# A change to a kernel

A Trainium2 kernel in raw Bass. Each change is traced through the code before it is run; then its result is given, and at the end why.

## The inputs

From the reference program:

~~~python
kernel_name = 'mk_lm_tower_d1_tok_ids1024_r4_292143'
~~~

The reference program's inputs, by name, type and shape:

~~~text
x: int32 [16, 512]
L0_tok_emb0: float32 [5000, 256]
L0_tok_emb1: float32 [5000, 64]
L0_tok_emb2: float32 [40000, 16]
L0_tok_emb3: float32 [217735, 4]
L0_tok_proj0: float32 [256, 256]
L0_tok_proj1: float32 [256, 64]
L0_tok_proj2: float32 [256, 16]
L0_tok_proj3: float32 [256, 4]
L0_attn_nu_log: float32 [256]
L0_attn_theta_log: float32 [256]
L0_attn_B_re: float32 [256, 256]
L0_attn_B_im: float32 [256, 256]
L0_attn_C_re: float32 [256, 256]
L0_attn_C_im: float32 [256, 256]
L0_attn_D_skip: float32 [256]
L0_ffn_clip_x: float32 [1]
L0_ffn_clip_down: float32 [1]
L0_ffn_w_gate: float32 [704, 256]
L0_ffn_w_up: float32 [704, 256]
L0_ffn_w_down: float32 [256, 704]
~~~

## The kernel

This version passes the check below. Parts that the changes do not touch are left out, as marked.

~~~python
from contextlib import ExitStack
import concourse.bass as bass
from concourse import mybir
F32 = mybir.dt.float32
F16 = mybir.dt.float16
BF16 = mybir.dt.bfloat16
I32 = mybir.dt.int32
ALU = mybir.AluOpType
ACT = mybir.ActivationFunctionType
AX = mybir.AxisListType
ALLMAX = bass.bass_isa.ReduceOp.max
P = 128
EPS = 1e-5
QMAX = 127.0
CUTS = (0, 5000, 10000, 50000, 267735)
ROUND = 12582912.0
B_SCALE = 16.0
TAU = 8
LOG2E = 1.4426950408889634
LN2_HI, LN2_LO = 0.693359375, -2.12194440054690583e-4
TWO_PI_HI, TWO_PI_LO = 6.28125, 1.9353071795864769e-3
EXP_C = (1 / 5040, 1 / 720, 1 / 120, 1 / 24, 1 / 6, 0.5, 1.0)
SIN_C = (1 / 362880, -1 / 5040, 1 / 120, -1 / 6)
COS_C = (-1 / 3628800, 1 / 40320, -1 / 720, 1 / 24, -0.5)
def first(n):
    return isinstance(n, int) and n == 0
def lm_tower(nc, x, tables, first_unit, proj, nu_log, theta_log, B_re, B_im, C_re, C_im, D_skip,
             clip_x, clip_down, w_gate, w_up, w_down, out, spill):
    NSEQ, T = x.shape
    D, NH, FF = proj[0].shape[0], nu_log.shape[0], w_gate.shape[0]
    NG, J = NSEQ // 4, T // TAU
    NS = NG * TAU
    NT = 2 * NS
    WID = [p.shape[1] for p in proj]
    KE = sum(WID)
    FC = -(-FF // P)
    NU = NS // 4
    HU = 11 * 512
    assert J == 64 and D == 256 and NH == 256 and sum(WID) == 340 and FF == 5 * P + 64
    with ExitStack() as ctx:
        def sb(name, shape, dt=F32):
            return ctx.enter_context(nc.sbuf_tensor(name, shape, dt))
        arena = sb("arena", [P, 52736])
        def at(start, n, dt=F32):
            v = arena[:, start:start + n]
            return v if dt == F32 else v.bitcast(dt)
        WORK = NU * HU
        Hid = at(0, WORK).rearrange("p (u c t) -> p u c t", c=11, t=512)
        Res = at(WORK - NT * D, NT * D).rearrange("p (n q d) -> p n q d", q=2, d=D)
        Bhi = at(0, 4096, F16).rearrange("p (t k m) -> p t k m", k=2, m=512)
# ... lines 51 to 56 left out
        V = at(14336, 1024).rearrange("p (c r w) -> p c r w", c=2, r=2)
# ... lines 58 to 66 left out
        PT = at(WORK + 3072, 768).rearrange("p (k d) -> p k d", k=3)
# ... lines 68 to 72 left out
        LATE = WORK + 6656
        Mask = at(LATE, 256).rearrange("p (i n) -> p i n", i=4)
        Idx = at(LATE + 256, NT, I32)
        FT = at(LATE + 320, 256).rearrange("p (c r j) -> p c r j", c=2, r=2)
# ... lines 77 to 88 left out
        WT = [at(WORK + 768 * i, 768, BF16).rearrange("p (k i) -> p k i", k=2) for i in range(2)]
        DT = at(WORK + 1536, 768, BF16).rearrange("p (c h) -> p c h", c=FC)
        Z = at(WORK + 2304, 1024).rearrange("p (i d) -> p i d", d=D)
# ... lines 92 to 98 left out
        Ring = [at(WORK + s, 512).rearrange("p (q d) -> p q d", q=2) for s in (5120, 6144, 6656, 7168)]
        Yt = [at(WORK + 512 * i, 512).rearrange("p (q d) -> p q d", q=2) for i in range(3)]
        YtOf = (Yt[0], Yt[1], Yt[0], Yt[2])
        SrowQ = Srow.rearrange("p (o d) -> p o d", o=1).to_broadcast([P, 2, D])
        assert WORK + 7680 == 52736
        idf = sb("idf", [P, P])
        idb = sb("idb", [P, P], BF16)
        RP = sb("RP", [P, 2, TAU])
        SC = sb("SC", [P, 48])
        TMP = at(WORK + 3840, 128)
        LN = at(LATE + 576, 32)
        MM = at(LATE + 640, 2 * NT).rearrange("p (i n) -> p i n", i=2)
# ... lines 111 to 113 left out
        CHK = 5
        def cols(a, n=1):
            return SC[:, a:a + n]
        ARG, E1, AMAX, AMAXA, HMAX, HMAXA = cols(0, 6), cols(6, 6), cols(12), cols(13), cols(14), cols(15)
        SIGX, SIGH = cols(16), cols(17)
        SX, INVX, SH, INVH = cols(18), cols(19), cols(20), cols(21)
        C1, S1, GAM = cols(22, 2), cols(24, 2), cols(26, 2)
        SWD, INVD = cols(28, 2), cols(30, 2)
        EPSC = cols(32)
        HM = sb("HM", [P, 5 * NU])
        SW = sb("SW", [P, 2, FC])
        INVW = sb("INVW", [P, 2, FC])
        psE = ctx.enter_context(nc.psum_tensor("psE", [P, 2, 512], F32))
        psH = ctx.enter_context(nc.psum_tensor("psH", [P, 2, D], F32))
        psX = ctx.enter_context(nc.psum_tensor("psX", [P, 2, 256], F32))
        psB = ctx.enter_context(nc.psum_tensor("psB", [P, 2, 512], F32))
        psC = ctx.enter_context(nc.psum_tensor("psC", [P, 2, 512], F32))
        JOBS = [(0, c) for c in range(5)] + [(None, 5)] + [(1, c) for c in range(5)]
        POOLED = (1, 7)
        NJ, NV = len(JOBS), len(JOBS) - len(POOLED)
        def chunk(j):
            e, c = JOBS[j]
            return 10 if c == 5 else 5 * e + c
        def made(u, j):
            return u * NV + len([i for i in range(j + 1) if i not in POOLED])
        def before(u, j, skip=()):
            for i in range(j - 3, -1, -3):
                if i not in skip:
                    return u, i
            last = [i for i in range(NJ) if i % 3 == j % 3 and i not in skip][-1]
            return None if first(u) else (u - 1, last)
        SilP = at(LATE + 512, 512)
        GateP = [psE[:, 0, :], psE[:, 1, :], psC[:, 0, :]]
        UpP = [psB[:, 0, :], psB[:, 1, :], psC[:, 1, :]]
        YP = [psH[:, :, :], psX[:, :, :]] + [q[:, 0, :].rearrange("p (q d) -> p q d", q=2) for q in (psE, psB)]
        WP = [[psE[:, k, :].bitcast(BF16) for k in range(2)],
              [q[:, :, :].rearrange("p q d -> p (q d)").bitcast(BF16) for q in (psH, psX)]]
        s = {name: ctx.enter_context(nc.semaphore(name)) for name in (
# ... lines 152 to 156 left out
            "w_scaled w_scaling w_int w_ps w_sb var2_ready sd2_ready "
            "amax amax_all x_scale zq zclip x_int xqT_ps xq gate_ps up_ps silu hidden "
            "hmax hmax_all h_scale ones_ready diag_ready srow_ps "
            "up_kept pooled hz hclip hq y_ps y_sb y_copied y_scaled y_added").split()}
        gathered = [ctx.enter_context(nc.semaphore(f"gathered{i}")) for i in range(3)]
        h1_in = [ctx.enter_context(nc.semaphore(f"h1_in{i}")) for i in range(4)]
        stored = [ctx.enter_context(nc.semaphore(f"stored{i}")) for i in range(4)]
        block = ctx.enter_context(nc.Block())
        @block.sync
        def _(sp):
# ... lines 167 to 178 left out
                sp.dma_start(Praw[:, :, k:k + w], p.rearrange("(m p) k -> p m k", p=P)).then_inc(s["proj_in"], 16)
                k += w
            for r, m in ((0, B_re), (1, B_im)):
                sp.dma_start(V[:, :, r, :], m.rearrange("(c p) d -> p c d", p=P)).then_inc(s["B_in"], 16)
            for r, m in ((0, C_re), (1, C_im)):
                sp.dma_start(Craw[:, r, :, :], m.rearrange("(m p) h -> p m h", p=P)).then_inc(s["C_in"], 16)
            sp.dma_start(Drow, D_skip.rearrange("(o n) -> o n", o=1).to_broadcast([P, D])).then_inc(s["D_in"], 16)
            def spill_steps(first, count):
                with sp.Fori(first, first + count) as n:
                    sp.wait_ge(s["h1_kept"], n + 2)
                    sp.dma_start(spill[:, bass.ds(n, 1), :],
                                 Res[:, bass.ds(n, 1), :, :].rearrange("p n q d -> p n (q d)")
                                 ).then_inc(s["spilled"], 16)
            def raw_weights(i, w, there):
                sp.dma_start(Wraw[i][:, 0:5, :], w[0:5 * P, :].rearrange("(r p) k -> p r k", p=P)).then_inc(there, 16)
                for e in range(2):
                    sp.dma_start(Wraw[i][64 * e:64 * e + 64, 5, :], w[5 * P:FF, :]).then_inc(there, 16)
            spill_steps(0, NS - 2 * TAU)
            sp.wait_ge(s["u_ps"], 2 * (NS - 5))
            sp.dma_start(Draw, w_down.rearrange("(m p) i -> p m i", p=P)).then_inc(s["wraw_in"], 16)
            raw_weights(0, w_gate, s["wraw_in"])
            spill_steps(NS - 2 * TAU, 3)
            sp.wait_ge(s["u_ps"], 2 * (NS - 2))
            raw_weights(1, w_up, s["wup_in"])
            spill_steps(NS - 2 * TAU + 3, 2 * TAU - 3)
            sp.wait_ge(s["spilled"], 16 * NS)
            sp.wait_ge(s["h_scale"], 1)
            outv = out.rearrange("(g q b) t d -> g q (b t) d", q=2, b=2).rearrange("g q (p t) d -> g t p q d", t=TAU)
            def load(n, i):
                sp.dma_start(Ring[i].rearrange("p (o q) d -> p o (q d)", o=1), spill[:, bass.ds(n, 1), :]
                             ).then_inc(h1_in[i], 16)
            for i in range(3):
                load(i, i)
            def store_steps(g, last):
                for t in range(TAU):
                    i = t % 4
                    sp.wait_ge(s["y_added"], g * TAU + (t + 1))
                    sp.dma_start(outv[g, t], Ring[i]
                                 ).then_inc(stored[i], 16)
                    if last and t + 3 >= TAU:
                        continue
                    j = (t + 3) % 4
                    if t == 0 and not isinstance(g, int):
                        sp.wait_ge(stored[j], g * 32)
                    elif t or g:
                        sp.wait_ge(stored[j], g * 32 + 16 * ((t + 3) // 4))
                    load(g * TAU + (t + 3), j)
            store_steps(0, False)
            with sp.Fori(1, NG - 1) as g:
                store_steps(g, False)
            store_steps(NG - 1, True)
            for i in range(4):
                sp.wait_ge(stored[i], 16 * NS // 4)
        @block.gpsimd
        def _(pool):
            pool.memset(idf[:, :], 0.0).then_inc(s["ident"], 1)
            pool.wait_ge(s["ident"], 1)
            pool.affine_select(out=idf[:, :], in_=idf[:, :], compare_op=ALU.not_equal, fill=1.0, base=0,
                               pattern=[[-1, P]], channel_multiplier=1).then_inc(s["ident"], 1)
            pool.wait_ge(s["ident"], 2)
            pool.tensor_copy(idb[:, :], idf[:, :]).then_inc(s["ident"], 1)
            pool.memset(EPSC, EPS).then_inc(s["ident"], 1)
            pool.memset(Emb[:, :, KE:384], 0.0).then_inc(s["filled"], 1)
            pool.memset(Car, 0.0).then_inc(s["filled"], 1)
            pool.memset(Loc[:, :, 0, :], 0.0).then_inc(s["filled"], 1)
            pool.memset(A8, 0.0).then_inc(s["filled"], 1)
            def gather(n):
                g, t = divmod(n, TAU)
                if n >= 3:
                    pool.wait_ge(s["masked"], n - 2)
                for q in range(2):
                    c = (2 * g + q) * TAU + t
                    pool.indirect_dma_start(Gat[:, n % 3, q, :], None, tables,
                                            bass.IndirectOffsetOnAxis(ap=Idx[:, c:c + 1], axis=0)
                                            ).then_inc(gathered[n % 3], 16)
            def mask(n):
                g, t = divmod(n, TAU)
                pool.wait_ge(gathered[n % 3], 32 * (n // 3 + 1))
                if n:
                    pool.wait_ge(s["emb_ps"], n)
                k = 0
                for i, w in enumerate(WID):
                    m = Mask[:, i, :].rearrange("p (g t) -> p g t", t=TAU)[:, 2 * g:2 * g + 2, t:t + 1]
                    last = pool.tensor_tensor(Emb[:, :, k:k + w], Gat[:, n % 3, :, 0:w],
                                              m.to_broadcast([P, 2, w]), ALU.mult)
                    k += w
                last.then_inc(s["masked"], 1)
            def residual(n):
                pool.wait_ge(s["x_ready"], n + 1)
                pool.tensor_tensor(Res[:, n, :, :], Xn,
                                   Drow.rearrange("p (o d) -> p o d", o=1).to_broadcast([P, 2, D]),
                                   ALU.mult).then_inc(s["skip_term"], 1)
                pool.wait_ge(s["skip_term"], n + 1)
                pool.tensor_tensor(Res[:, n, :, :], Res[:, n, :, :], Hin, ALU.add).then_inc(s["res_ready"], 1)
            pool.wait_ge(s["index_ready"], 1)
            for n in range(3):
                gather(n)
            for n in range(2):
                mask(n)
                gather(n + 3)
            mask(2)
            gather(5)
            pool.wait_ge(s["D_in"], 16)
            for n in range(NS):
                residual(n)
                if n + 3 < NS:
                    mask(n + 3)
                if n + 6 < NS:
                    gather(n + 6)
            pool.wait_ge(s["amax"], 1)
            pool.partition_all_reduce(AMAXA, AMAX, P, ALLMAX).then_inc(s["amax_all"], 1)
            def product(u, e):
                pool.wait_ge(s["up_kept"], u * 2 + (e + 1))
                h = Hid[:, u, chunk(POOLED[e]), :]
                pool.tensor_tensor(h, h, SilP, ALU.mult).then_inc(s["pooled"], 1)
            with pool.Fori(0, NU) as u:
                for e in range(2):
                    product(u, e)
            pool.wait_ge(s["hmax"], 1)
            pool.partition_all_reduce(HMAXA, HMAX, P, ALLMAX).then_inc(s["hmax_all"], 1)
            with pool.Fori(0, NG) as g:
                for t in range(TAU):
                    i = t % 4
                    pool.wait_ge(h1_in[i], g * 32 + 16 * (t // 4 + 1))
                    if t % 2:
                        pool.wait_ge(s["y_copied"], g * (TAU // 2) + (t // 2 + 1))
                        pool.tensor_tensor(YtOf[i], YtOf[i], SrowQ, ALU.mult).then_inc(s["y_scaled"], 1)
                        pool.wait_ge(s["y_scaled"], g * (TAU // 2) + (t // 2 + 1))
                    else:
                        pool.wait_ge(s["y_sb"], g * (TAU // 2) + (t // 2 + 1))
                    pool.tensor_tensor(Ring[i], Ring[i], YtOf[i], ALU.add).then_inc(s["y_added"], 1)
        @block.scalar
        def _(act):
            act.wait_ge(s["projT_ps"], 1)
            act.activation(PT[:, 0:2, :], psC[:, 0, :].rearrange("p (k d) -> p k d", k=2), ACT.Copy
                           ).then_inc(s["projT_sb"], 1)
            act.activation(TMP[:, 44:45], idf[:, 0:1], ACT.Copy).then_inc(s["h1_kept"], 1)
            act.activation(PT[0:KE - 256, 2, :], psC[0:KE - 256, 1, 0:D], ACT.Copy).then_inc(s["projT_sb"], 1)
            act.wait_ge(s["gamma_sq"], 1)
            act.activation(TMP[:, 0:2], GAM, ACT.Sqrt).then_inc(s["gamma_rt"], 1)
            def embT(n):
                act.wait_ge(s["emb_ps"], n + 1)
                if not first(n):
                    act.wait_ge(s["h_ps"], n)
                act.activation(EmbT, psE[:, :, 0:384], ACT.Copy).then_inc(s["emb_sb"], 1)
            def statistics(n):
                act.wait_ge(s["h_ps"], n + 1)
                if not first(n):
                    act.wait_ge(s["res_ready"], n)
                for q in range(2):
                    last = act.activation(Hin[:, q, :], psH[:, q, :], ACT.Copy, accum_out=LN[:, q:q + 1])
                last.then_inc(s["h_sb"], 1)
                act.wait_ge(s["h_sb"], n + 1)
                act.activation(LN[:, 2:4], LN[:, 0:2], ACT.Copy, scale=-1 / D).then_inc(s["mean1"], 1)
                act.wait_ge(s["mean1"], n + 1)
                if not first(n):
                    act.wait_ge(s["xT_ps"], n)
                for q in range(2):
                    last = act.activation(Xn[:, q, :], Hin[:, q, :], ACT.Square, bias=LN[:, 2 + q:3 + q],
                                          accum_out=LN[:, 4 + q:5 + q])
                last.then_inc(s["var_ready"], 1)
                act.wait_ge(s["var_ready"], n + 1)
                act.activation(LN[:, 6:8], LN[:, 4:6], ACT.Sqrt, scale=1 / D, bias=EPSC).then_inc(s["sd_ready"], 1)
            def normed(n):
                act.wait_ge(s["ln_ready"], n + 1)
                for q in range(2):
                    last = act.activation(Xn[:, q, :], Hin[:, q, :], ACT.Identity, scale=LN[:, 8 + q:9 + q],
                                          bias=LN[:, 10 + q:11 + q])
                last.then_inc(s["x_ready"], 1)
            def x_high(n):
                act.wait_ge(s["xT_ps"], n + 1)
                if not first(n):
                    act.wait_ge(s["u_ps"], 2 * n)
                act.activation(Xhi, psX[:, :, :], ACT.Copy).then_inc(s["x_hi"], 1)
            def put_away(n, src=Hout):
                act.wait_ge(s["h1"], n + 2)
                for q in range(2):
                    last = act.activation(Res[:, n, q, :], src[:, q, :], ACT.Copy, accum_out=LN[:, 12 + q:13 + q])
                last.then_inc(s["sum2"], 1)
                act.wait_ge(s["sum2"], n + 1)
                act.activation(NM2[:, bass.ds(n * 2, 2)], LN[:, 12:14], ACT.Copy, scale=-1 / D)
                act.activation(LN[:, 14:16], LN[:, 12:14], ACT.Copy, scale=-1 / D).then_inc(s["mean2"], 1)
                act.wait_ge(s["mean2"], n + 1)
                for q in range(2):
                    last = act.activation(Junk[q], src[:, q, :], ACT.Square, bias=LN[:, 14 + q:15 + q],
                                          accum_out=LN[:, 16 + q:17 + q])
                last.then_inc(s["h1_kept"], 1)
                act.wait_ge(s["h1_kept"], n + 2)
                act.activation(SQ2[:, bass.ds(n * 2, 2)], LN[:, 16:18], ACT.Copy).then_inc(s["stat2"], 1)
            def step(n, keeps):
                statistics(n + 2)
                embT(n + 3)
                normed(n + 2)
                if keeps:
                    put_away(n - TAU - 1)
                x_high(n + 1)
            act.wait_ge(s["ident"], 4)
            def turn(t):
                act.wait_ge(s["turned"], t + 1)
                for c in range(2):
                    for r in range(2):
                        last = act.activation(Tv[:, c, r, :], V[:, c, 1 - r, :], ACT.Copy, scale=S1[:, c:c + 1])
                last.then_inc(s["turn_terms"], 1)
            def b_high(t):
                act.wait_ge(s["BT_ps"], t + 1)
                act.activation(Bhi[:, t, :, :], psC[:, :, :], ACT.Copy).then_inc(s["B_hi"], 1)
            def turn_c(t):
                act.wait_ge(s["C_turned"], t + 1)
                for c in range(2):
                    for r in range(2):
                        last = act.activation(Tc[:, c, r, :], Ct[:, t, c, 1 - r, :], ACT.Copy, scale=S1[:, c:c + 1])
                last.then_inc(s["C_terms"], 1)
# ... lines 391 to 406 left out
            with act.Fori(0, TAU - 1) as t:
                turn_c(t)
                step(t + TAU + 1, True)
            with act.Fori(2 * TAU, NS - 3) as n:
                step(n, True)
            statistics(NS - 1)
            normed(NS - 1)
# ... lines 414 to 440 left out
            def normed2(k, i):
                if i == 0 and not first(k):
                    act.wait_ge(s["x_int"], k)
                c = k * 4 + i
                act.activation(Z[:, i, :], Res[:, 2 * k + i // 2, i % 2, :], ACT.Identity,
                               scale=A2[:, bass.ds(c, 1)], bias=B2[:, bass.ds(c, 1)]).then_inc(s["zq"], 1)
            def x_ints(k, e):
                act.wait_ge(s["xqT_ps"], k + 1)
                act.activation(Xq[e], psX[:, :, :].bitcast(BF16), ACT.Copy).then_inc(s["xq"], 1)
            def gates(u, more):
                for j, (e, c) in enumerate(JOBS):
# ... lines 452 to 455 left out
                    elif before(u, j, POOLED):
                        act.wait_ge(s["hidden"], made(*before(u, j, POOLED)))
                    act.activation(SilP if j in POOLED else Sil[j % 3], GateP[j % 3], ACT.Silu, scale=SW[:, 0, c:c + 1]
                                   ).then_inc(s["silu"], 1)
                    if j in POOLED:
                        act.wait_ge(s["up_ps"], u * NJ + (j + 1))
                        act.activation(Hid[:, u, chunk(j), :], UpP[j % 3], ACT.Copy, scale=SW[:, 1, c:c + 1]
                                       ).then_inc(s["up_kept"], 1)
                    half, i = (0, j) if j < 5 else (1, j - 6)
# ... lines 465 to 474 left out
            gates(0, 2)
            with act.Fori(1, NU - 1) as u:
                gates(u, 2)
            gates(NU - 1, 0)
            act.wait_ge(s["h_scale"], 1)
            def scaled(u, i):
                a, b = ((10, 11), (0, 5), (5, 10))[i]
                act.activation(Hid[:, u, a:b, :], Hid[:, u, a:b, :], ACT.Copy, scale=INVH).then_inc(s["hz"], 1)
            def copied(u, i):
                act.wait_ge(s["y_ps"], u * 4 + (i + 1))
                if not first(u):
                    act.wait_ge(s["y_added"], u * 4 + (i - 3))
                act.activation(YtOf[i], YP[i], ACT.Copy).then_inc(s["y_copied"], 1)
# ... lines 488 to 490 left out
            def unit(u, more):
                copied(u, 1)
                if more:
                    scaled(u + 2, 0)
                    scaled(u + 2, 1)
                copied(u, 3)
                if more:
                    scaled(u + 2, 2)
            unit(0, True)
            with act.Fori(1, NU - 2) as u:
                unit(u, True)
            for u in range(NU - 2, NU):
                unit(u, False)
        @block.vector
        def _(dve):
            links = [0]
            def link(ins):
                links[0] += 1
                ins.then_inc(s["chain"], 1)
                dve.wait_ge(s["chain"], links[0])
            def ts(*a):
                link(dve.tensor_scalar(*a))
            def tt(*a):
                link(dve.tensor_tensor(*a))
            def stt(*a):
                link(dve.scalar_tensor_tensor(*a))
            def exponential(dst, src, n):
                a, r, q = TMP[:, 0:n], TMP[:, 8:8 + n], TMP[:, 16:16 + n]
                ts(r, src, -87.0, 88.0, ALU.max, ALU.min)
                ts(a, r, LOG2E, ROUND, ALU.mult, ALU.add)
                ts(a, a, -ROUND, None, ALU.add)
# ... lines 522 to 529 left out
            dve.wait_ge(s["ids_in"], 32)
            link(dve.tensor_copy(Idf, Ids))
            for i, cut in enumerate(CUTS):
                last = dve.tensor_scalar(Ge[:, i, :], Idf, float(cut), None, ALU.is_ge)
            link(last)
            link(dve.tensor_tensor(Mask, Ge[:, 0:4, :], Ge[:, 1:5, :], ALU.subtract))
            link(dve.memset(Off, 0.0))
            for i, w in enumerate(WID):
                ts(Term, Idf, float(w // 4), float(first_unit[i] - CUTS[i] * (w // 4)), ALU.mult, ALU.add)
# ... lines 539 to 544 left out
            ts(E1[:, 4:6], E1[:, 4:6], 1.0, None, ALU.add)
            link(dve.reciprocal(SC[:, 16:18], E1[:, 4:6]))
            ts(ARG[:, 0:2], E1[:, 0:2], -1.0, None, ALU.mult)
            ts(ARG[:, 4:6], E1[:, 0:2], -2.0, None, ALU.mult)
            th, a, t, t2 = E1[:, 2:4], TMP[:, 32:34], TMP[:, 34:36], TMP[:, 36:38]
            qs, qc = TMP[:, 38:40], TMP[:, 40:42]
            xa, xr, xq = TMP[:, 0:6], TMP[:, 8:14], TMP[:, 16:22]
            dve.tensor_scalar(xr, ARG, -87.0, 88.0, ALU.max, ALU.min)
            ts(a, th, 1 / (TWO_PI_HI + TWO_PI_LO), ROUND, ALU.mult, ALU.add)
            dve.tensor_scalar(xa, xr, LOG2E, ROUND, ALU.mult, ALU.add)
# ... lines 555 to 579 left out
            dve.tensor_scalar(C1, qs, -2.0, 1.0, ALU.mult, ALU.add)
            stt(TMP[:, 24:30], xq, 1.0, xa, ALU.add, ALU.mult)
            dve.tensor_copy(RP[:, :, 0], TMP[:, 24:26])
            ts(GAM, TMP[:, 28:30], -1.0, 1.0, ALU.mult, ALU.add)
            ts(GAM, GAM, EPS, None, ALU.add)
            dve.memset(TMP[:, 30:31], 0.0).then_inc(s["gamma_sq"], 1)
            def double(re, im, q):
                dve.tensor_tensor(q, im, im, ALU.mult)
                stt(im, im, 2.0, re, ALU.mult, ALU.mult)
                ts(re, q, -2.0, 1.0, ALU.mult, ALU.add)
            double(C1, S1, qs)
            dve.wait_ge(s["gamma_rt"], 1)
            link(dve.reciprocal(TMP[:, 2:4], TMP[:, 0:2]))
            tt(TMP[:, 2:4], TMP[:, 2:4], GAM, ALU.mult)
            tt(TMP[:, 2:4], TMP[:, 2:4], TMP[:, 0:2], ALU.add)
            ts(GAM, TMP[:, 2:4], 0.5 / B_SCALE, None, ALU.mult)
            dve.wait_ge(s["B_in"], 32)
            dve.tensor_scalar(V[:, :, :, :], V[:, :, :, :], B_SCALE, None, ALU.mult).then_inc(s["turned"], 1)
# ... lines 598 to 603 left out
            LNK = 4
            def layernorm(n):
                base = [0]
                def link_ln(ins):
                    base[0] += 1
                    ins.then_inc(s["ln_chain"], 1)
                    dve.wait_ge(s["ln_chain"], n * LNK + base[0])
# ... lines 611 to 621 left out
            def x_low(n):
                dve.wait_ge(s["x_hi"], n + 1)
                dve.tensor_tensor(Xlo, psX[:, :, :], Xhi, ALU.subtract).then_inc(s["x_lo"], 1)
            def scan(n, t):
                if not (isinstance(n, int) and n < TAU) and n is not t:
                    dve.wait_ge(s["full"], n - (TAU - 1))
                for c in range(2):
                    dve.wait_ge(s["u_ps"], n * 2 + (c + 1))
                    dve.scalar_tensor_tensor(Loc[:, c, t + 1, :], Loc[:, c, t, :], RP[:, c, 0:1], psB[:, c, :],
                                             ALU.mult, ALU.add).then_inc(s["local"], 1)
                dve.wait_ge(s["local"], n * 2 + 2)
            def carries(g, c):
                base = [c * CHK]
                def link_c(ins):
                    base[0] += 1
                    ins.then_inc(s["coarse"], 1)
                    dve.wait_ge(s["coarse"], g * (2 * CHK) + base[0])
# ... lines 639 to 661 left out
            def complete(n, t, full=Full, buffers=1):
                if not first(n):
                    dve.wait_ge(s["c_ps"], (n + 1 - buffers) * 2)
                for c in range(2):
                    last = dve.scalar_tensor_tensor(full[:, c, :], Car[:, c, :, :, :].rearrange("p r b j -> p (r b j)"),
                                                    RP[:, c, t:t + 1] if isinstance(t, int) else RP[:, c, bass.ds(t, 1)],
                                                    Loc[:, c, t + 1, :], ALU.mult, ALU.add)
                last.then_inc(s["full"], 1)
            def residual(n, ps=psC, hout=Hout, buffers=1):
                dve.wait_ge(s["c_ps"], n * 2 + 2)
                dve.wait_ge(s["res_ready"], n + 1)
                dve.wait_ge(s["h1_kept"], n + 2 - buffers)
                if not first(n):
                    dve.wait_ge(s["stat1"], n)
                dve.tensor_tensor(hout, Res[:, n, :, :], ps[:, :, 0:D], ALU.add).then_inc(s["h1"], 1)
            def extremes(n, hout=Hout):
                dve.wait_ge(s["h1"], n + 2)
                dve.tensor_reduce(MM[:, 0, bass.ds(n * 2, 2)], hout, AX.X, ALU.max)
                dve.tensor_reduce(MM[:, 1, bass.ds(n * 2, 2)], hout, AX.X, ALU.min).then_inc(s["stat1"], 1)
            dve.wait_ge(s["filled"], 4)
            dve.memset(TMP[:, 0:1], 0.0).then_inc(s["h1"], 1)
            def b_low(t):
                dve.wait_ge(s["B_hi"], t + 1)
                dve.tensor_tensor(Blo[:, t, :, :], psC[:, :, :], Bhi[:, t, :, :], ALU.subtract).then_inc(s["B_lo"], 1)
            def turn(t):
                dve.wait_ge(s["turn_terms"], t + 1)
                dve.wait_ge(s["BT_ps"], t + 1)
                for c in range(2):
                    for r in range(2):
                        last = dve.scalar_tensor_tensor(V[:, c, r, :], V[:, c, r, :], C1[:, c:c + 1], Tv[:, c, r, :],
                                                        ALU.mult, ALU.subtract if r else ALU.add)
                last.then_inc(s["turned"], 1)
            def turn_c(t):
                dve.wait_ge(s["C_terms"], t + 1)
                for c in range(2):
                    for r in range(2):
                        last = dve.scalar_tensor_tensor(Ct[:, t + 1, c, r, :], Ct[:, t, c, r, :], C1[:, c:c + 1],
                                                        Tc[:, c, r, :], ALU.mult, ALU.subtract if r else ALU.add)
                last.then_inc(s["C_turned"], 1)
            def angles(m):
                k = min(m, J - 1 - m)
                for c in range(2):
                    for i, im in ((0, 1), (1, 0)):
                        last = dve.tensor_scalar(FTt[:, i, c, 0:k], FT[:, c, 1, 1:1 + k], FT[:, c, im, m:m + 1],
                                                 None, ALU.mult)
                link(last)
                for c in range(2):
                    for i in range(2):
                        last = dve.scalar_tensor_tensor(FT[:, c, i, m + 1:m + 1 + k], FT[:, c, 0, 1:1 + k],
                                                        FT[:, c, i, m:m + 1], FTt[:, i, c, 0:k], ALU.mult,
                                                        ALU.add if i else ALU.subtract)
                link(last)
            layernorm(0)
            x_low(0)
            b_low(0)
            layernorm(1)
            for t in range(TAU):
# ... lines 719 to 721 left out
                if t == 0:
                    e8re, e8im = TMP[:, 40:42], TMP[:, 42:44]
                    dve.tensor_copy(e8re, C1)
                    link(dve.tensor_copy(e8im, S1))
                    for _ in range(3):
                        double(e8re, e8im, TMP[:, 38:40])
                    dve.memset(FT[:, :, 0, 0:1], 1.0)
                    dve.memset(FT[:, :, 1, 0:1], 0.0)
                    dve.tensor_copy(FT[:, :, 0, 1], e8re)
                    link(dve.tensor_copy(FT[:, :, 1, 1], e8im))
                elif t < 6:
                    if t == 1:
                        angles(1)
                    angles(2 ** t)
                elif t == 6:
                    for a, b in ((0, 1), (1, 2), (3, 4)):
                        for c in range(2):
                            last = dve.tensor_scalar(RP[:, c, a + 1:a + 1 + b], RP[:, c, 0:b], RP[:, c, a:a + 1],
                                                     None, ALU.mult)
                        link(last)
                    for c in range(2):
                        blocks = A8[:, c, :].rearrange("p (b j) -> p b j", j=J)[:, :, 1:J]
                        last = dve.tensor_scalar(blocks, blocks, RP[:, c, TAU - 1:TAU], None, ALU.add)
                    link(last)
                scan(t, t)
                x_low(t + 1)
                if t < TAU - 1:
                    b_low(t + 1)
            def opening(g, n, reads):
                carries(g - 1, 0)
                layernorm(n + 2)
                if reads:
                    residual(n - TAU - 1)
                carries(g - 1, 1)
                x_low(n + 1)
                complete(n - TAU, 0)
                scan(n, 0)
                if reads:
                    extremes(n - TAU - 1)
            def step(n, t, more=2):
                if more > 1:
                    layernorm(n + 2)
                residual(n - TAU - 1)
                complete(n - TAU, t)
                extremes(n - TAU - 1)
                scan(n, t)
                if more:
                    x_low(n + 1)
            opening(1, TAU, False)
            turn_c(0)
            step(TAU + 1, 1)
            with dve.Fori(1, TAU - 1) as t:
                turn_c(t)
                step(t + (TAU + 1), t + 1)
            dve.wait_ge(s["C_turned"], TAU)
            with dve.Fori(2, NG - 1) as g:
                opening(g, g * TAU, True)
                with dve.Fori(1, TAU) as t:
                    step(g * TAU + t, t)
            opening(NG - 1, NS - TAU, True)
            with dve.Fori(1, TAU - 3) as t:
                step(t + (NS - TAU), t)
            dve.wait_ge(s["wraw_in"], 16 * 4)
            dve.tensor_reduce(SWD, Draw, AX.X, ALU.max, apply_absolute_value=True)
            link(dve.tensor_reduce(SW[:, 0, :], Wraw[0], AX.X, ALU.max, apply_absolute_value=True))
            step(NS - 3, TAU - 3)
            dve.wait_ge(s["wup_in"], 16 * 3)
            link(dve.tensor_reduce(SW[:, 1, :], Wraw[1], AX.X, ALU.max, apply_absolute_value=True))
            dve.tensor_scalar(SW[:, :, :], SW[:, :, :], 1 / QMAX, None, ALU.mult)
            ts(SWD, SWD, 1 / QMAX, None, ALU.mult)
            dve.reciprocal(INVW[:, :, :], SW[:, :, :])
            dve.reciprocal(INVD, SWD).then_inc(s["w_scaled"], 1)
            step(NS - 2, TAU - 2, 1)
            step(NS - 1, TAU - 1, 0)
            carries(NG - 1, 0)
            residual(NS - 1 - TAU)
            carries(NG - 1, 1)
            complete(NS - TAU, 0)
            extremes(NS - 1 - TAU)
            dve.wait_ge(s["res_ready"], NS)
            complete(NS - TAU + 1, 1, Full2, 2)
            def last_pair(t):
                n = NS - TAU + t
                residual(n, psC, Hout, 1 if t == 0 else 2)
                if t + 2 < TAU:
                    complete(n + 2, t + 2, Full, 2)
                extremes(n, Hout)
                residual(n + 1, psB, Hout2, 2)
                if t + 3 < TAU:
                    complete(n + 3, t + 3, Full2, 2)
                extremes(n + 1, Hout2)
            dve.wait_ge(s["w_scaling"], 1)
            for i in range(2):
                dve.tensor_scalar(Wint[i], Wraw[i], ROUND, -ROUND, ALU.add, ALU.add)
            dve.tensor_scalar(Dint[:, :, 0:FF], Draw, ROUND, -ROUND, ALU.add, ALU.add)
            dve.tensor_scalar(Dint[:, :, FF:FF + 64], Draw[:, :, FF - 64:FF], ROUND, -ROUND, ALU.add, ALU.add
                              ).then_inc(s["w_int"], 1)
            last_pair(0)
            last_pair(2)
            last_pair(4)
            last_pair(6)
            dve.wait_ge(s["stat1"], NS)
            dve.wait_ge(s["stat2"], NS)
            dve.tensor_scalar(V2, SQ2, 1 / D, EPS, ALU.mult, ALU.add).then_inc(s["var2_ready"], 1)
            link(dve.tensor_tensor(T2[:, 0, :], MM[:, 0, :], NM2, ALU.add))
            link(dve.scalar_tensor_tensor(T2[:, 1, :], MM[:, 1, :], -1.0, NM2, ALU.mult, ALU.subtract))
            tt(T2[:, 0, :], T2[:, 0, :], T2[:, 1, :], ALU.max)
            dve.wait_ge(s["sd2_ready"], 1)
            link(dve.reciprocal(A2, Y2))
            tt(V2, V2, A2, ALU.mult)
            tt(V2, V2, A2, ALU.mult)
            ts(V2, V2, -0.5, 1.5, ALU.mult, ALU.add)
            tt(A2, A2, V2, ALU.mult)
            tt(T2[:, 0, :], T2[:, 0, :], A2, ALU.mult)
            dve.tensor_reduce(AMAX, T2[:, 0, :], AX.X, ALU.max).then_inc(s["amax"], 1)
            dve.wait_ge(s["amax_all"], 1)
            ts(SX, AMAXA, SIGX, 1 / QMAX, ALU.mult, ALU.mult)
            link(dve.reciprocal(INVX, SX))
            ts(A2, A2, INVX, None, ALU.mult)
            tt(B2, NM2, A2, ALU.mult)
            dve.tensor_scalar(SW[:, :, :], SW[:, :, :], SX, None, ALU.mult).then_inc(s["x_scale"], 1)
            def largest(u, i):
                a, b = ((2, 5), (0, 2), (10, 11), (7, 10), (5, 7))[i]
                dve.tensor_reduce(HM[:, bass.ds(u * 5 + i, 1)], Hid[:, u, a:b, :], AX.XY, ALU.max,
                                  apply_absolute_value=True)
            def x_round(k):
                dve.wait_ge(s["zq"], k * 4 + 4)
                dve.tensor_scalar(Z, Z, QMAX, -QMAX - 1.0, ALU.min, ALU.max).then_inc(s["zclip"], 1)
                dve.wait_ge(s["zclip"], k + 1)
                if not first(k):
                    dve.wait_ge(s["xqT_ps"], k)
                dve.tensor_scalar(Xint, Z, ROUND, -ROUND, ALU.add, ALU.add).then_inc(s["x_int"], 1)
            def hidden(u, more):
                for j, (e, c) in enumerate(JOBS):
                    if j not in POOLED:
                        dve.wait_ge(s["silu"], u * NJ + (j + 1))
                        dve.wait_ge(s["up_ps"], u * NJ + (j + 1))
                        dve.scalar_tensor_tensor(Hid[:, u, chunk(j), :], UpP[j % 3], SW[:, 1, c:c + 1], Sil[j % 3],
                                                 ALU.mult, ALU.mult).then_inc(s["hidden"], 1)
                    if j == 2 and not first(u):
                        dve.wait_ge(s["pooled"], u * 2)
                        largest(u - 1, 4)
                    if j in (4, 10) and more:
                        x_round(u * 2 + (2 if j == 4 else 3))
                    if j == 5:
                        dve.wait_ge(s["hidden"], made(u, j))
                        largest(u, 0)
                    if j == 6:
                        dve.wait_ge(s["pooled"], u * 2 + 1)
                        largest(u, 1)
                    if j == 8:
                        largest(u, 2)
                    if j == 10:
                        dve.wait_ge(s["hidden"], made(u, j))
                        largest(u, 3)
            x_round(0)
            x_round(1)
            dve.wait_ge(s["spilled"], 16 * NS)
            hidden(0, True)
            with dve.Fori(1, NU - 1) as u:
                hidden(u, True)
            hidden(NU - 1, False)
            dve.wait_ge(s["pooled"], 2 * NU)
            largest(NU - 1, 4)
            link(dve.memset(Yt[0], 1.0))
            link(dve.memset(TMP[:, 0:1], 0.0))
            dve.tensor_reduce(HMAX, HM[:, :], AX.X, ALU.max).then_inc(s["hmax"], 1)
            for m in range(2):
                last = dve.tensor_scalar(Yt[1][:, 0, m * P:(m + 1) * P], idf[:, :], SWD[:, m:m + 1], None, ALU.mult)
            last.then_inc(s["diag_ready"], 1)
            dve.wait_ge(s["hmax_all"], 1)
            ts(SH, HMAXA, SIGH, 1 / QMAX, ALU.mult, ALU.mult)
            dve.wait_ge(s["srow_ps"], 1)
            dve.tensor_scalar(Srow, psH[:, 0, :], SH, None, ALU.mult)
            dve.reciprocal(INVH, SH).then_inc(s["h_scale"], 1)
            def integers(u, i, odd):
                a, b = ((10, 11), (0, 5), (5, 10))[i]
                dve.wait_ge(s["hz"], u * 3 + (i + 1))
                dve.tensor_scalar(Hid[:, u, a:b, :], Hid[:, u, a:b, :], QMAX, -QMAX - 1.0, ALU.min, ALU.max
                                  ).then_inc(s["hclip"], 1)
                dve.wait_ge(s["hclip"], u * 3 + (i + 1))
                if i == 0:
                    if isinstance(u, int) and u == 1:
                        dve.wait_ge(s["hq"], 3)
                    elif not first(u):
                        dve.wait_ge(s["y_ps"], (u - 1) * 4)
                dve.tensor_scalar(Hq[odd][:, a:b, :], Hid[:, u, a:b, :], ROUND, -ROUND, ALU.add, ALU.add
                                  ).then_inc(s["hq"], 1)
            def results(u, i):
                dve.wait_ge(s["y_ps"], u * 4 + (i + 1))
                if i > 1 or not first(u):
                    dve.wait_ge(s["y_added"], u * 4 + i - 1)
                dve.tensor_tensor(YtOf[i], YP[i], SrowQ, ALU.mult).then_inc(s["y_sb"], 1)
            def unit(u, odd):
                integers(u + 1, 0, 1 - odd)
                results(u, 0)
                integers(u + 1, 1, 1 - odd)
                results(u, 2)
                integers(u + 1, 2, 1 - odd)
            for i in range(3):
                integers(0, i, 0)
            unit(0, 0)
            with dve.Fori(0, NU // 2 - 1) as v:
                unit(v * 2 + 1, 1)
                unit(v * 2 + 2, 0)
            for i in (0, 2):
                results(NU - 1, i)
        @block.tensor
        def _(pe):
            pe.wait_ge(s["ident"], 3)
            pe.wait_ge(s["proj_in"], 64)
            for m in range(2):
                for k in range(2):
                    pe.transpose(psC[:, 0, k * D + m * P:k * D + (m + 1) * P], Praw[:, m, k * P:(k + 1) * P], idf[:, :])
                last = pe.transpose(psC[0:KE - 256, 1, m * P:(m + 1) * P], Praw[:, m, 256:KE], idf[:, :])
            last.then_inc(s["projT_ps"], 1)
            pe.wait_ge(s["C_in"], 32)
            for c in range(2):
                for r in range(2):
                    for m in range(2):
                        last = pe.transpose(psB[:, c, r * D + m * P:r * D + (m + 1) * P],
                                            Craw[:, r, m, c * P:(c + 1) * P], idf[:, :])
            last.then_inc(s["CT_ps"], 1)
            def emb(n):
                pe.wait_ge(s["masked"], n + 1)
                if not first(n):
                    pe.wait_ge(s["emb_sb"], n)
                for q in range(2):
                    for k in range(3):
                        last = pe.transpose(psE[:, q, k * P:(k + 1) * P], Emb[:, q, k * P:(k + 1) * P], idf[:, :])
                last.then_inc(s["emb_ps"], 1)
            def project(n):
                pe.wait_ge(s["emb_sb"], n + 1)
                if not first(n):
                    pe.wait_ge(s["h_sb"], n)
                for q in range(2):
                    for k in range(3):
                        w = P if k < 2 else KE - 256
                        last = pe.matmul(psH[:, q, :], EmbT[0:w, q, k * P:(k + 1) * P], PT[0:w, k, :],
                                         start=k == 0, stop=k == 2)
                last.then_inc(s["h_ps"], 1)
            def x_turned(n):
                pe.wait_ge(s["x_ready"], n + 1)
                if not first(n):
                    pe.wait_ge(s["x_lo"], n)
                for q in range(2):
                    for k in range(2):
                        last = pe.transpose(psX[:, k, q * P:(q + 1) * P], Xn[:, q, k * P:(k + 1) * P], idf[:, :])
                last.then_inc(s["xT_ps"], 1)
            def drive(n, t):
                pe.wait_ge(s["x_lo"], n + 1)
                if not first(n):
                    pe.wait_ge(s["local"], n * 2)
                for c in range(2):
                    for r in range(2):
                        m = (2 * c + r) * P
                        j = 0
                        for k in range(2):
                            for w, v in ((Bhi, Xhi), (Bhi, Xlo), (Blo, Xhi)):
                                last = pe.matmul(psB[:, c, r * D:(r + 1) * D], w[:, t, k, m:m + P], v[:, k, :],
                                                 start=j == 0, stop=j == 5)
                                j += 1
                    last.then_inc(s["u_ps"], 1)
# ... lines 985 to 1002 left out
            def b_turned(t):
                pe.wait_ge(s["turned"], t + 1)
                if not first(t):
                    pe.wait_ge(s["B_lo"], t)
                for c in range(2):
                    for r in range(2):
                        for k in range(2):
                            m = (2 * c + r) * P
                            last = pe.transpose(psC[:, k, m:m + P], V[:, c, r, k * P:(k + 1) * P], idf[:, :])
                last.then_inc(s["BT_ps"], 1)
# ... lines 1013 to 1016 left out
            def step(n, t, more, before):
                if more > 1:
                    project(n + 2)
                if more > 2:
                    emb(n + 3)
                if more:
                    x_turned(n + 1)
                if before is not None:
                    for q in range(2):
                        read_out(n - TAU - 1, before, q)
                drive(n, t)
            def first_group(t):
                project(t + 2)
                emb(t + 3)
                x_turned(t + 1)
                b_turned(t + 1)
                drive(t, t)
# ... lines 1034 to 1055 left out
            def last_outputs(ts):
                for t in ts:
                    for q in range(2):
                        read_out(t + (NS - TAU), t, q, True)
            last_outputs(range(2))
            pe.wait_ge(s["w_int"], 1)
# ... lines 1062 to 1074 left out
            def x_turned2(k):
                pe.wait_ge(s["x_int"], k + 1)
                if not first(k):
                    pe.wait_ge(s["xq"], k)
                ps = psX[:, :, :].bitcast(BF16)
                for i in range(4):
                    for h in range(2):
                        last = pe.transpose(ps[:, h, i * P:(i + 1) * P], Xint[:, i, h * P:(h + 1) * P], idb[:, :])
                last.then_inc(s["xqT_ps"], 1)
            def products(i, j, ps, done):
                e, c = JOBS[j]
                for b in (0, 1) if c == 5 else (e,):
                    p, w = (slice(64 * b, 64 * b + 64), 64) if c == 5 else (slice(0, P), P)
                    for h in range(2):
                        last = pe.matmul(ps[p, :], WT[i][:, h, c * P:c * P + w], Xq[b][:, h, :],
                                         start=h == 0, stop=h == 1)
                last.then_inc(done, 1)
            def gate(u, j):
                if j in (0, 5):
                    pe.wait_ge(s["xq"], u * 2 + (1 if j == 0 else 2))
                if before(u, j):
                    v, i = before(u, j)
                    pe.wait_ge(s["silu"], v * NJ + (i + 1))
                products(0, j, GateP[j % 3], s["gate_ps"])
            def gate_up(u, more):
                for j in range(NJ):
                    gate(u, j)
                    if before(u, j):
                        v, i = before(u, j)
                        if i in POOLED:
                            pe.wait_ge(s["up_kept"], v * 2 + (POOLED.index(i) + 1))
                        else:
                            pe.wait_ge(s["hidden"], made(v, i))
                    products(1, j, UpP[j % 3], s["up_ps"])
                    if j == 2 or (j == 8 and more):
                        x_turned2(u * 2 + (1 if j == 2 else 2))
            pe.wait_ge(s["w_sb"], 6)
            x_turned2(0)
            gate_up(0, True)
            with pe.Fori(1, NU - 1) as u:
                gate_up(u, True)
            gate_up(NU - 1, False)
            pe.wait_ge(s["diag_ready"], 1)
            pe.matmul(psH[:, 0, :], Yt[0].rearrange("p q d -> p (q d)")[:, 0:P], Yt[1][:, 0, :], start=True, stop=True
                      ).then_inc(s["srow_ps"], 1)
            def unit(u, odd):
# ... lines 1121 to 1138 left out
            unit(1, 1)
            with pe.Fori(1, NU // 2) as v:
                unit(v * 2, 0)
                unit(v * 2 + 1, 1)
def kernel(**inputs):
# ... lines 1144 to 1148 left out
    def given(name, a):
        a = np.ascontiguousarray(a)
        arrays[name] = a
        return nc.dram_tensor(name, a.shape, mybir.dt.from_np(a.dtype), kind="ExternalInput").ap()
# ... lines 1153 to 1163 left out
    out = nc.dram_tensor("out", (b, t, d), F32, kind="ExternalOutput").ap()
    spill = nc.dram_tensor("spill", (P, b * t // 256, 2 * d), F32).ap()
    lm_tower(nc, x, tables, first_unit, proj, *ssm, *ffn, out, spill)
    return run_bass_kernel_spmd(nc, [arrays], core_ids=[0]).results[0]["out"]
~~~

## The check

Each version is built for the chip and then run in the instruction-level simulator with its race detector on. The run must end, and the outputs must be finite and agree with the reference within bounds. A version can fail by a data race, a semaphore race, a deadlock, NaN or inf, wrong values, a read of memory that it has not written, or a refusal by the build. The simulator fills memory that was never written with NaN and refuses most reads of bytes that still belong to an earlier tile.

## Change 1, to the kernel above

~~~diff
--- before.py
+++ after.py
@@ -271,11 +271,13 @@
                 pool.wait_ge(s["skip_term"], n + 1)
                 pool.tensor_tensor(Res[:, n, :, :], Res[:, n, :, :], Hin, ALU.add).then_inc(s["res_ready"], 1)
             pool.wait_ge(s["index_ready"], 1)
-            for n in range(3):
+            for n in range(2):
                 gather(n)
-            for n in range(2):
-                mask(n)
-                gather(n + 3)
+            mask(0)
+            gather(2)
+            gather(3)
+            mask(1)
+            gather(4)
             mask(2)
             gather(5)
             pool.wait_ge(s["D_in"], 16)
@@ -883,9 +885,9 @@
             hidden(NU - 1, False)
             dve.wait_ge(s["pooled"], 2 * NU)
             largest(NU - 1, 4)
-            link(dve.memset(Yt[0], 1.0))
-            link(dve.memset(TMP[:, 0:1], 0.0))
+            dve.wait_ge(s["hidden"], NV * NU)
             dve.tensor_reduce(HMAX, HM[:, :], AX.X, ALU.max).then_inc(s["hmax"], 1)
+            dve.memset(Yt[0], 1.0)
             for m in range(2):
                 last = dve.tensor_scalar(Yt[1][:, 0, m * P:(m + 1) * P], idf[:, :], SWD[:, m:m + 1], None, ALU.mult)
             last.then_inc(s["diag_ready"], 1)
~~~

### Trace

1. The diff, hunk by hunk.
 - Pool prologue: the opening order of `gather` and `mask` changes. It touches `Gat` slots `n % 3`, `gathered[0..2]`, `masked`, `emb_ps`, `Emb`.
 - Vector tail: `link(dve.memset(Yt[0], 1.0))` and `link(dve.memset(TMP[:, 0:1], 0.0))` go, each with an increment of and a wait on `chain`. `dve.wait_ge(s["hidden"], NV * NU)` comes before the `HMAX` reduce, and an unlinked `dve.memset(Yt[0], 1.0)` after it. It touches `HM`, `HMAX`, `Yt[0]`, `TMP`, `chain`, `hidden`, `hmax`, `diag_ready`.

2. Sizes. `WORK + 7680 == 52736` gives WORK = 45056, and WORK = NU * 5632 gives NU = 8, so NS = 32 and NG = 4. NJ = 11, NV = 9. `HM` has 40 columns.

3. Pool order is now g0, g1, m0, g2, g3, m1, g4, m2, g5. Can a gather overwrite a slot still being read? g3 writes slot 0 after `masked >= 1`, posted by m0. g4 writes slot 1 after `masked >= 2`, posted by m1. g5 writes slot 2 after `masked >= 3`. g2 uses slot 2 for the first time, and its n < 3 needs no wait. Slots are protected.

4. Can a mask pass early on mixed DMA increments? m0 needs `gathered[0] >= 32`, and only g0's two DMAs of 16 have been issued there. g3 adds to it only after that wait. m1 needs `gathered[1] >= 32` with only g1 outstanding, and g4 follows m1. m2 needs `gathered[2] >= 32` with only g2 outstanding. Each threshold is the full count.

5. Can the prologue stick? m1 also waits `emb_ps >= 1`, which `emb(0)` posts after `masked >= 1`. m0 precedes it and depends on nothing later. In the main loop mask(3) needs `gathered[0] >= 64`, supplied by g3. Every gather is still issued once, so hunk 1 holds.

6. Vector tail: does `chain` keep its count? `links[0]` rises in Python with each increment, so two fewer increments go with two lower thresholds. The next `ts(SH, ...)` waits for exactly its own value. No hang follows.

7. The added wait: `hidden` reaches 9 * 8 = 72. For the last unit, `made(7, 10)` is 63 + 9 = 72, and `hidden(NU - 1, False)` already waits for that before `largest(u, 3)`. The new wait is met at once and no further increment is involved. It orders the products in `Hid`; `largest` posts nothing on `hidden`.

8. What orders `HM` before its reader? `largest(7, 3)` writes column 38, then comes the wait `pooled >= 16`, posted by GpSimd. `largest(7, 4)` writes column 39 with a bare `dve.tensor_reduce(HM[:, ...])` and no increment. Next come the satisfied `hidden` wait and then `dve.tensor_reduce(HMAX, HM[:, :], ...)`, which reads all 40 columns. In the earlier version two Vector memsets followed `largest(7, 4)`, each completion awaited on `chain`, so the in-order engine had finished the write before the read.

9. Might queue order alone close it? The Trainium skill's Vector engine page states that the DRAIN does not make a same-engine read-after-write safe; a semaphore or one intervening DVE op removes the measured staleness. Here neither exists: a wait is handled by the sequencer, and the relocated memset stands after the reader. Column 39 is both the newest write and the last element read. The kernel also awaits its own completions elsewhere, as in `zclip` before `Xint` and `hclip` before `Hq`. The pair is unordered.

10. `Yt[0]` for the ones matmul: the memset comes before the diagonal `tensor_scalar` pair on the same engine, whose last instruction posts `diag_ready`, and PE waits for that. Vector completes in order, so the ones have landed. `Yt[0]` and `Yt[1]` alias `WT[0]` and the start of `WT[1]`, but the last `up_ps >= 88` wait in `hidden(7, False)` shows PE's final products done.

11. `TMP[:, 0:1]` loses a zero write. No printed line after it reads that element, so no unwritten read appears. The diagonal reads `idf` and `SWD`, both settled far earlier.

12. Weighing: hunk 1 closes in every count. The one fault is the read of `HM` by the `HMAX` reduce directly behind `largest(NU - 1, 4)`, with the new wait on a semaphore that write never raises. It is present on every schedule, since no increment connects the two, and a detector should report it before any wrong scale reaches the outputs. The forecast is a data race on `HM`.

Verdict before the run: it fails with a data race (chance of passing: 4 in 100).

### Result

The version failed with a data race.

~~~text
RaceCondition: Single-core race (core 0)
READ(HM) without proper synchronization with prior op WRITE(HM) which is DVE instruction #958, but this READ is only synchronized with DVE instructions through #957.
Prior Instruction I-3658 : DVE TensorReduce wait:S[hidden]>=72 out=[dt.float32@HM_set+38:[[40, 128], [1, 1]]] in=[dt.float32@arena_set+43008:[[52736, 128], [512, 3], [1, 512]]] op=AluOpType.max axis=AxisListType.XY apply_absolute_value=True 
Current Instruction I-3662 : DVE TensorReduce wait:S[hidden]>=72 out=[dt.float32@SC_set+14:[[48, 128], [1, 1]]] in=[dt.float32@HM_set:[[40, 128], [1, 40]]] op=AluOpType.max axis=AxisListType.X  update:S[hmax]++1
~~~

## Trying a fix

Steps 8 and 9 found this. The earlier write, DVE #958 at `HM_set+38`, is one of the bare `largest` reduces; the `HMAX` reduce, I-3662, is ordered only through #957. The newest `HM` write, `largest(NU - 1, 4)`, needs its own awaited increment, which also covers #958.

~~~diff
--- before.py
+++ after.py
@@ -845,6 +845,6 @@
             def largest(u, i):
                 a, b = ((2, 5), (0, 2), (10, 11), (7, 10), (5, 7))[i]
-                dve.tensor_reduce(HM[:, bass.ds(u * 5 + i, 1)], Hid[:, u, a:b, :], AX.XY, ALU.max,
-                                  apply_absolute_value=True)
+                return dve.tensor_reduce(HM[:, bass.ds(u * 5 + i, 1)], Hid[:, u, a:b, :], AX.XY, ALU.max,
+                                         apply_absolute_value=True)
             def x_round(k):
                 dve.wait_ge(s["zq"], k * 4 + 4)
@@ -885,5 +885,5 @@
             hidden(NU - 1, False)
             dve.wait_ge(s["pooled"], 2 * NU)
-            largest(NU - 1, 4)
+            link(largest(NU - 1, 4))
             dve.wait_ge(s["hidden"], NV * NU)
             dve.tensor_reduce(HMAX, HM[:, :], AX.X, ALU.max).then_inc(s["hmax"], 1)
~~~

`link` puts a `chain` increment on the write of column 39 and waits for it; Vector completes in order, so all earlier columns are covered too. The increment and threshold rise together outside every `Fori`, so later `chain` waits still match. The late ones memset stays covered by `diag_ready`. The remaining risk is a second fault hidden behind this one, in the gather order or the moved memset; the printed counts show none. Chance of passing: 94 in 100.

The patched version passed the check.

The pass confirms that one awaited increment on the column 39 write orders all of `HM` before the `HMAX` reduce, a cure; the patched version was not run on a chip. It gives up one of the two `chain` round trips the change removed. The kept `dve.wait_ge(s["hidden"], NV * NU)` is redundant and could go. No run tested the `gather` hunk alone.

## Why change 1 failed

The deciding rule, that the DRAIN does not make a same-engine read-after-write safe, comes from the Trainium skill's Vector engine page. Before the change, the awaited `link(dve.memset(Yt[0], 1.0))` alone already stood after both unordered writes, columns 38 and 39, and so covered them.

On a chip, the page's measurements had one intervening Vector op remove staleness, so column 38 probably lands. Column 39 is written directly before the reduce, so a stale value and a wrong `SH` are likely when it holds the maximum (not run).

The trace in hindsight. The forecast was right. Steps 8 and 9 decided it. Step 12 is false in "The one fault is the read of `HM` by the `HMAX` reduce directly behind `largest(NU - 1, 4)`": two writes are unordered, columns 38 and 39, and the message names 38. Step 8 listed that write, but step 9 followed only column 39. The counts 72, 88 and 40 recount correctly. The patched version keeps the new `gather` order, the unlinked `Yt[0]` memset and the missing `TMP` write, so its pass settles steps 3 to 5, 10 and 11 for the checker. Step 5 rested partly on left-out lines: `emb` is printed, but the call `emb(0)` that must post the first `emb_ps` is not.

To carry over. When linked instructions between Vector writes and a Vector read are removed, check that a remaining wait is on a completion at or after the last write; a wait on a semaphore raised only before those writes orders none of them.
